# A change to a kernel

A Trainium2 kernel in raw Bass. Each change is traced through the code before it is run; then its result is given, and at the end why.

## The inputs

From the reference program:

~~~python
kernel_name = 'mk_audio_tower_d4_tok_audfeat256_r4_ff6eda'
~~~

The reference program's inputs, by name, type and shape:

~~~text
x: float32 [4, 750, 64]
L0_tok_w_real: float32 [64, 64, 16]
L0_tok_w_imag: float32 [64, 64, 16]
L0_tok_phases: float32 [16]
L0_attn_f_in_w: float32 [256, 64]
L0_attn_f_conv_w: float32 [128, 4]
L0_attn_f_conv_b: float32 [128]
L0_attn_f_xproj_w: float32 [36, 128]
L0_attn_f_dt_w: float32 [128, 4]
L0_attn_f_dt_b: float32 [128]
L0_attn_f_A_log: float32 [128, 16]
L0_attn_f_D: float32 [128]
L0_attn_f_out_w: float32 [64, 128]
L0_attn_b_in_w: float32 [256, 64]
L0_attn_b_conv_w: float32 [128, 4]
L0_attn_b_conv_b: float32 [128]
L0_attn_b_xproj_w: float32 [36, 128]
L0_attn_b_dt_w: float32 [128, 4]
L0_attn_b_dt_b: float32 [128]
L0_attn_b_A_log: float32 [128, 16]
L0_attn_b_D: float32 [128]
L0_attn_b_out_w: float32 [64, 128]
L0_ffn_Wq_pk: float32 [64, 512]
L0_ffn_pk_keys: float32 [2, 64, 8, 32]
L0_ffn_Wq: float32 [64, 512]
L0_ffn_keys_table: float32 [32768, 64]
L0_ffn_values_table: float32 [32768, 64]
L0_ffn_Wo: float32 [512, 64]
L1_attn_A: float32 [64]
L1_attn_B: float32 [64, 64]
L1_attn_C: float32 [64, 64]
L1_attn_h0: float32 [64]
L1_ffn_gamma: float32 [64]
L1_ffn_beta: float32 [64]
L1_ffn_Wr: float32 [64, 8]
L1_ffn_br: float32 [8]
L1_ffn_W1: float32 [8, 64, 128]
L1_ffn_b1: float32 [8, 128]
L1_ffn_W2: float32 [8, 128, 64]
L1_ffn_b2: float32 [8, 64]
L2_attn_wq: float32 [1024, 64]
L2_attn_wkv: float32 [128, 64]
L2_attn_wo: float32 [64, 1024]
L2_attn_q_norm_w: float32 [64]
L2_attn_k_norm_w: float32 [64]
L2_ffn_gate_w: float32 [64, 8]
L2_ffn_gate_b: float32 [8]
L2_ffn_w1: float32 [8, 64, 256]
L2_ffn_b1: float32 [8, 256]
L2_ffn_w2: float32 [8, 256, 64]
L2_ffn_b2: float32 [8, 64]
L3_attn_Wqk: float32 [128, 64]
L3_attn_Wv: float32 [64, 64]
L3_attn_Wpos: float32 [8, 3]
L3_attn_bpos: float32 [8]
L3_attn_Wproj: float32 [64, 64]
L3_attn_bproj: float32 [64]
L3_attn_gating: float32 [8]
L3_ffn_gate_w: float32 [64, 8]
L3_ffn_gate_b: float32 [8]
L3_ffn_W1: float32 [8, 64, 128]
L3_ffn_b1: float32 [8, 128]
L3_ffn_W2: float32 [8, 128, 64]
L3_ffn_b2: float32 [8, 64]
~~~

## The kernel

This version passes the check below. Parts that the changes do not touch are left out, as marked.

~~~python
import numpy as np
import concourse.bass as bass
from concourse import mybir
from concourse.alu_op_type import AluOpType as ALU
ACT = mybir.ActivationFunctionType
AX = mybir.AxisListType
F32 = mybir.dt.float32
BF16 = mybir.dt.bfloat16
U32 = mybir.dt.uint32
I32 = mybir.dt.int32
P = 128
B = 4
S_IN = 750
TAPS = 16
T = S_IN - TAPS + 1
NT = -(-T // P)
TP = NT * P
TAIL = T - (NT - 1) * P
TW = 736
D = 64
XC = TP + TAPS + 1
# ... lines 22 to 24 left out
DI, DS, DTR, DC = 128, 16, 4, 4
PH, NK, DK, TOPK = 8, 64, 32, 16
NKV = NK * NK
ROW = [TOPK // (a + 1) for a in range(TOPK)]
START = [sum(ROW[:a]) for a in range(TOPK)]
NCAND = sum(ROW)
GROUPS = [(a, ROW.count(ROW[a]), ROW[a]) for a in range(TOPK) if a == 0 or ROW[a] != ROW[a - 1]]
E = 8
CAP = -(-5 * B * T // (4 * E))
# ... lines 34 to 45 stand in the diff
    w |= {"pk_wq": (D, PH * D), "pk_wo": (P, 4 * D)}
    w |= {"ssm_A": (D, 1), "ssm_h0": (D, 1), "ssm_B": (D, D), "ssm_C": (D, D)}
    w |= {"gamma": (P, D), "beta": (P, D)}
    for m, f in (("m1", 128), ("m2", 256), ("m3", 128)):
        w |= {m + "_g": (D + 1, E), m + "_w1": (D, E * f), m + "_b1": (P, E * f // P), m + "_w2": (P, E * f // P * D),
# ... lines 51 to 57 stand in the diff
    return {"cv_r": (P, TAPS // 2 * D), "cv_i": (P, TAPS // 2 * D), "cv_ph": (P, TAPS // 2),
            "pk_q": (DK, 2 * PH * D), "pk_k": (DK, 2 * PH * NK)}
def columns(layout):
    at, place = 0, {}
    for name, (rows, cols) in layout.items():
        place[name] = (rows, at, cols)
        at += cols
    return place, at
class Core:
    def __init__(self, nc):
# ... lines 68 to 70 left out
        self.ps = nc.alloc_psum_tensor("psum", [P, 8, 512], F32)
        self.kept = {}
        self.last = None
        def sb(name, shape, dt=F32):
            return nc.alloc_sbuf_tensor(name, shape, dt)
# ... lines 76 to 88 left out
        self.yT = sb("normed_T", [D + 1, TP])
# ... lines 90 to 93 left out
        self.arena = sb("arena", [P, ARENA])
        self.at = 0
        self.kv = sb("gathered", [P, NT, 2, PH * D])
        self.poso = self.kv[:, :, :, :].rearrange("p t s n -> p (t s n)")[:, 0:B * NT * D].rearrange(
            "p (b t d) -> p b t d", b=B, t=NT)
        self.pv = sb("product_values", [P, NT, PH * D])
        n = NT * PH * TOPK
        self.idx, self.idx_next = sb("rows", [P, n], I32), sb("rows_next", [P, 2, n], I32)
        self.wgt, self.wgt_next = sb("row_weights", [P, n]), sb("row_weights_next", [P, 2, n])
        self.fetch = Fetch(self)
    def W(self, name):
        rows, at, cols = self.place[name]
        return self.w[0:rows, at:at + cols]
    def take(self, cols, rows=P, dt=F32):
        at = self.at
        self.at += cols
        assert self.at <= ARENA, (self.at, ARENA)
        v = self.arena[0:rows, at:at + cols]
        return v if dt == F32 else v.bitcast(dt)
    def free(self, at=0):
        self.at = at
    def sems(self, stage, names):
        if stage not in self.kept:
            self.kept[stage] = [self.nc.alloc_semaphore(f"{stage}_{n}") for n in names]
        return self.kept[stage]
# ... lines 119 to 125 left out
HALF = TOPK // 2
SLOTS = 4
LEAD = 2
class Fetch:
    def __init__(self, c):
        self.c = c
        self.rows = [c.nc.alloc_sbuf_tensor(f"fetched_{s}", [P, HALF, 2 * D], F32) for s in range(SLOTS)]
        self.part = c.nc.alloc_sbuf_tensor("fetched_sum", [P, 2 * D], F32)
        self.landed = [c.nc.alloc_semaphore(f"rows_landed_{s}") for s in range(SLOTS)]
        self.used, self.chain = c.nc.alloc_semaphore("rows_used"), c.nc.alloc_semaphore("rows_chain")
# ... lines 136 to 142 left out
    def limit(self):
        return min(self.total, self.eaten + LEAD) * HALF if self.active else 0
    def issue(self, pool, upto, most=1 << 30):
        c = self.c
        while self.active and self.started < upto and most:
            f, k = divmod(self.started, HALF)
            s = f % SLOTS
            if f >= SLOTS and k == 0:
                pool.wait_ge(self.used, f - SLOTS + 1)
            n = f // 2 * TOPK + f % 2 * HALF + k
            pool.indirect_dma_start(self.rows[s][:, k, :], None, self.table,
                                    bass.IndirectOffsetOnAxis(ap=c.idx[:, n:n + 1], axis=0)).then_inc(self.landed[s], 16)
            self.started += 1
            most -= 1
# ... lines 157 to 163 left out
    def link(self, dve, ins):
        self.links += 1
        ins.then_inc(self.chain, 1)
        dve.wait_ge(self.chain, self.links)
    def eat(self, dve):
# ... lines 169 to 177 left out
        nc.vector.tensor_reduce(part if f % 2 else o, rs, AX.X, ALU.add).then_inc(self.used, 1)
# ... lines 179 to 182 left out
    def finish(self):
# ... lines 184 to 186 left out
            def _(dve):
                while self.eaten < self.total:
                    self.eat(dve)
            @block.gpsimd
            def _(pool):
                c.clear(pool, c.last)
                self.issue(pool, self.total * HALF)
                for s in range(SLOTS):
                    pool.wait_ge(self.landed[s], 16 * HALF * (self.total // SLOTS))
        with c.nc.Block() as block:
            @block.gpsimd
            def _(pool):
                pool.dma_reset(range(self.landed[0].num, self.landed[-1].num + 1))
                pool.sem_clear(range(self.landed[0].num, self.chain.num + 1))
        c.last = None
        self.active = False
def linker(eng, sem, start=0):
    n = [start]
    def link(ins):
        n[0] += 1
        ins.then_inc(sem, 1)
        eng.wait_ge(sem, n[0])
    return link
def bc(ap, shape, axis):
    return ap.unsqueeze(axis).to_broadcast(shape)
def setup(c, weights, raw):
# ... lines 213 to 216 left out
    def R(name):
        rows, at, cols = place[name]
# ... lines 219 to 221 left out
    loaded, chain, trig, folded, anz, gz = c.sems("setup", ["loaded", "chain", "trig", "folded", "A", "gate"])
    with nc.Block() as block:
        @block.sync
        def _(sp):
            sp.dma_start(rw[:, :], raw).then_inc(loaded, 16)
            sp.dma_start(c.w[:, :], weights).then_inc(loaded, 16)
        @block.scalar
        def _(act):
            act.wait_ge(loaded, 32)
            for k, d in enumerate("fb"):
                act.activation(c.An[:, k, :], c.W(d + "_alog"), ACT.Exp).then_inc(anz, 1)
            act.activation(c.sg[:, :], c.W("ga_g"), ACT.Sigmoid).then_inc(gz, 1)
            act.wait_ge(trig, 1)
            act.activation(tr[2], tr[0], ACT.Sin, scale=TWO_PI).then_inc(trig, 1)
            act.activation(tr[3], tr[1], ACT.Sin, scale=TWO_PI).then_inc(trig, 1)
# ... lines 237 to 248 left out
            link(nc.vector.tensor_copy(c.bselb[:, :], c.W("bsel")))
# ... lines 250 to 268 left out
        def _(pe):
            pe.wait_ge(loaded, 32)
            for n in range(2 * PH):
                last = pe.matmul(c.ps[0:D, n // PH, n % PH * NK:(n % PH + 1) * NK], R("pk_q")[:, n * D:(n + 1) * D],
                                 R("pk_k")[:, n * NK:(n + 1) * NK], start=True, stop=True)
            last.then_inc(folded, 1)
    c.last = "setup"
TWO_PI = 6.283185307179586
ROUND = 12582912.0
def conv(c, x, b):
# ... lines 279 to 281 left out
    loaded, made = c.sems("conv", ["loaded", "made"])
    with nc.Block() as block:
        @block.sync
        def _(sp):
            sp.dma_start(xT[:, 0:XC - 1], x[bass.ds(b * P, P), :]).then_inc(loaded, 16)
        @block.tensor
        def _(pe):
            pe.wait_ge(loaded, 16)
            for i in range(NT):
                for m in range(TAPS // 2):
                    last = pe.matmul(c.ps[:, 0, i * D:(i + 1) * D], xT[:, i * P + 2 * m:(i + 1) * P + 2 * m],
                                     c.convw[:, m, :], start=(m == 0), stop=(m == TAPS // 2 - 1))
            last.then_inc(made, 1)
        @block.vector
        def _(dve):
            c.fetch.hook(dve, 8)
            c.fetch.hook(dve, 8)
            dve.wait_ge(made, 1)
            nc.vector.tensor_copy(c.h[:, :, :].rearrange("p t d -> p (t d)"), c.ps[:, 0, 0:NT * D])
        @block.gpsimd
        def _(pool):
            c.clear(pool, c.last)
            c.fetch.issue(pool, c.fetch.limit())
    c.last = "conv"
def norm(c, src, affine=None, stage="ln"):
    nc = c.nc
    chain, var, root, normed, turned = c.sems(stage, ["chain", "var", "root", "normed", "turned"])
# ... lines 309 to 311 left out
    with nc.Block() as block:
        @block.vector
        def _(dve):
# ... lines 315 to 320 left out
            nc.vector.tensor_scalar(v, s, 1.0 / D, LN_EPS, ALU.mult, ALU.add).then_inc(var, 1)
            dve.wait_ge(root, 1)
            link(nc.vector.reciprocal(r, std))
            if affine:
                link(nc.vector.tensor_tensor(c.y[:, :, :], c.y[:, :, :], bc(r, full, 2), ALU.mult))
                link(nc.vector.tensor_tensor(c.y[:, :, :], c.y[:, :, :], bc(affine[0], full, 1), ALU.mult))
                nc.vector.tensor_tensor(c.y[:, :, :], c.y[:, :, :], bc(affine[1], full, 1), ALU.add).then_inc(normed, 1)
# ... lines 328 to 331 left out
        def _(pe):
            pe.wait_ge(normed, 1)
            for i in range(NT):
                last = pe.transpose(c.ps[0:D, i // 4, i % 4 * P:(i % 4 + 1) * P], c.y[:, i, :], c.W("ident"))
                if i in (3, NT - 1):
                    last.then_inc(turned, 1)
        @block.scalar
        def _(act):
            act.wait_ge(var, 1)
            nc.scalar.activation(std, v, ACT.Sqrt).then_inc(root, 1)
            for k, (lo, hi) in enumerate(((0, 4), (4, NT))):
                act.wait_ge(turned, k + 1)
                nc.scalar.activation(c.yT[0:D, lo * P:hi * P], c.ps[0:D, k, 0:(hi - lo) * P], ACT.Copy)
        @block.gpsimd
        def _(pool):
            c.clear(pool, c.last)
            c.fetch.issue(pool, c.fetch.limit())
    c.last = stage
def mamba(c):
# ... lines 351 to 354 left out
    xc, sz, dt, dtx = (c.take(TW) for _ in range(4))
    bcb = c.take(TW // 2, 96, BF16)
    dA = [c.take(TW) for _ in range(2)]
    dBu = [c.take(TW) for _ in range(2)]
# ... lines 359 to 365 left out
    (chain, padded, projected, evacuated, convolved, activated, low, lowcopied, dtproj, soft, dtready,
     split, bready, cready, decay, inp, state, outp, summed, gated, aready, prod) = c.sems("mamba", [
# ... lines 368 to 370 left out
    def two(bank, rows=P):
        return c.ps[0:rows, bank:bank + 2, 0:H]
    def halves(v, rows=P):
        return v.rearrange("p (s n) -> p s n", s=2)
    sums = []
    with nc.Block() as block:
        @block.tensor
        def _(pe):
            for k, d in enumerate("fb"):
                if k:
                    pe.wait_ge(outp, DS)
# ... lines 382 to 414 left out
            pe.wait_ge(outp, 2 * DS)
# ... lines 416 to 421 left out
        def _(act):
            for k, d in enumerate("fb"):
# ... lines 424 to 427 left out
                nc.scalar.activation(halves(xin[:, DC - 1:]), two(0), ACT.Copy).then_inc(evacuated, 1)
                act.wait_ge(projected, 2 * k + 2)
                nc.scalar.activation(halves(sz), two(2), ACT.Silu).then_inc(activated, 1)
                act.wait_ge(convolved, 3 * k + 3)
                nc.scalar.activation(xc, v, ACT.Silu, bias=c.W(d + "_cb")).then_inc(activated, 1)
                act.wait_ge(low, k + 1)
                nc.scalar.activation(halves(dlow), two(4, DTR), ACT.Copy).then_inc(lowcopied, 1)
                act.wait_ge(dtproj, k + 1)
                nc.scalar.activation(halves(ea), two(0), ACT.Abs, bias=c.W(d + "_dtb")).then_inc(aready, 1)
                nc.scalar.activation(halves(eb), two(0), ACT.Relu, bias=c.W(d + "_dtb")).then_inc(soft, 1)
                act.wait_ge(aready, 3 * k + 1)
                nc.scalar.activation(ec, ea, ACT.Exp, scale=-1.0).then_inc(aready, 1)
                act.wait_ge(aready, 3 * k + 2)
                nc.scalar.activation(ed, ec, ACT.Ln, bias=1.0).then_inc(aready, 1)
                act.wait_ge(dtready, k + 1)
                for n in range(DS):
# ... lines 444 to 446 left out
                    nc.scalar.activation(dA[g % 2], dt, ACT.Exp, scale=c.An[:, k, n:n + 1]).then_inc(decay, 1)
        @block.vector
        def _(dve):
            link = linker(dve, chain)
            for k, d in enumerate("fb"):
# ... lines 452 to 459 left out
                for j in range(DC - 1):
                    nc.vector.scalar_tensor_tensor(out=v, in0=xin[:, j:j + TW], scalar=cw[:, j:j + 1], in1=v,
                                                   op0=ALU.mult, op1=ALU.add).then_inc(convolved, 1)
                    dve.wait_ge(convolved, 3 * k + j + 1)
                dve.wait_ge(low, k + 1)
                if k:
                    dve.wait_ge(cready, DS)
                link(nc.vector.tensor_copy(halves(bcb[0:32, :]), two(6, 32)))
                link(nc.vector.tensor_tensor(halves(r1), two(6, 32), halves(bcb[0:32, :]), ALU.subtract))
                link(nc.vector.tensor_copy(mid, r1))
                link(nc.vector.tensor_tensor(r2, r1, mid, ALU.subtract))
                link(nc.vector.tensor_copy(bcb[32:64, :], mid))
                nc.vector.tensor_copy(bcb[64:96, :], r2).then_inc(split, 1)
                dve.wait_ge(aready, 3 * k + 3)
                dve.wait_ge(soft, k + 1)
# ... lines 475 to 488 stand in the diff
                        dve.wait_ge(summed, (g - 2) // DS * (DS + 1) + (g - 2) % DS + 2)
                    nc.vector.tensor_tensor(halves(hc[g % 2]), halves(hs[g % 2]), two(o + 2), ALU.mult).then_inc(outp, 1)
                    sums.append((c.fetch.eaten * HALF, c.fetch.limit()))
                    c.fetch.hook(dve, 1.7)
            dve.wait_ge(prod, 1)
            hf = c.h[:, :, :].rearrange("p t d -> p (t d)")
            link(nc.vector.tensor_tensor(hf, hf, c.ps[:, 0, 0:NT * D], ALU.add))
            link(nc.vector.tensor_tensor(c.h[:, :, :], c.h[:, :, :], c.y[:, :, :], ALU.add))
        @block.gpsimd
        def _(pool):
            c.clear(pool, c.last)
            nc.gpsimd.memset(xin[:, 0:DC - 1], 0.0).then_inc(padded, 1)
            for k in range(2):
                nc.gpsimd.memset(yd[k][:, TW:TP], 0.0).then_inc(padded, 1)
            for k, d in enumerate("fb"):
# ... lines 504 to 506 left out
                for n in range(DS):
# ... lines 508 to 510 left out
                    pool.wait_ge(summed, k * (DS + 1) + n + 1)
                    nc.gpsimd.tensor_tensor(yacc, yacc, hc[g % 2], ALU.add).then_inc(summed, 1)
                    c.fetch.issue(pool, sums[g][1], most=2)
                pool.wait_ge(summed, (k + 1) * (DS + 1))
                nc.gpsimd.tensor_tensor(yd[k][:, 0:TW], yacc, sz, ALU.mult).then_inc(gated, 1)
            c.fetch.issue(pool, c.fetch.limit())
    c.last = "mamba"
def topk(c, b):
# ... lines 519 to 522 left out
    rest = c.take(2 * PH * NK).rearrange("p (s h k) -> p s h k", s=2, h=PH)
# ... lines 524 to 530 left out
    pos = c.take(PH * TOPK, dt=U32).rearrange("p (h k) -> p h k", h=PH)
# ... lines 532 to 536 left out
    chain, scored, copied, taken, shift, expd = c.sems("topk", ["chain", "scored", "copied", "taken", "shift", "exp"])
    def largest(dve, link, lists):
        for src, _, top, _ in lists:
# ... lines 540 to 542 left out
        for src, left, top, _ in lists:
# ... lines 544 to 546 left out
        for _, left, top, _ in lists:
# ... lines 548 to 555 left out
    with nc.Block() as block:
        @block.tensor
        def _(pe):
            for i in range(NT):
                if i >= 2:
                    pe.wait_ge(copied, i - 1)
                for s in range(2):
                    last = pe.matmul(c.ps[:, i % 2 * 2 + s, :], c.yT[0:D, i * P:(i + 1) * P],
                                     c.fold[:, s, :, :].rearrange("p h k -> p (h k)"), start=True, stop=True)
                last.then_inc(scored, 1)
        @block.scalar
        def _(act):
            for i in range(NT):
                act.wait_ge(scored, i + 1)
                if i >= 2:
                    act.wait_ge(taken, i - 1)
                nc.scalar.activation(sim[i % 2].rearrange("p (s n) -> p s n", s=2),
                                     c.ps[:, i % 2 * 2:i % 2 * 2 + 2, :], ACT.Copy).then_inc(copied, 1)
# ... lines 574 to 579 left out
        def _(dve):
            link = linker(dve, chain)
            nc.vector.tensor_copy(c.hall[:, one(b), :], c.h[:, :, :].rearrange("p t d -> p (t d)").unsqueeze(1))
            for i in range(NT):
                dve.wait_ge(copied, i + 1)
# ... lines 585 to 603 left out
                nc.vector.tensor_tensor(shifted, best, best[:, :, 0:1].to_broadcast([P, PH, TOPK]),
                                        ALU.subtract).then_inc(shift, 1)
# ... lines 606 to 623 left out
        def _(pool):
            c.clear(pool, c.last)
            c.fetch.issue(pool, c.fetch.limit())
    c.last = "topk"
def pk_project(c, kv, q, kT):
    nc = c.nc
    made, copied = c.sems("pkp", ["made", "copied"])
    n_units = 2 * (PH // 2) + 2 * (PH // 2)
    with nc.Block() as block:
        @block.tensor
        def _(pe):
            u = 0
            for hp in range(PH // 2):
                for s in range(2):
                    if u >= 4:
                        pe.wait_ge(copied, u - 3)
                    pe.matmul(c.ps[:, u % 4, 0:TP // 2], c.W("pk_wq")[:, hp * P:(hp + 1) * P],
                              c.yT[0:D, s * TP // 2:(s + 1) * TP // 2], start=True, stop=True).then_inc(made, 1)
                    u += 1
            for hp in range(PH // 2):
                for s in range(2):
                    pe.wait_ge(copied, u - 3)
# ... lines 646 to 648 left out
                    last.then_inc(made, 1)
                    u += 1
        @block.scalar
        def _(act):
            for u in range(n_units):
                act.wait_ge(made, u + 1)
                hp, s = u % 8 // 2, u % 2
                dst = (q[:, s * NT // 2:(s + 1) * NT // 2, hp, :] if u < 8 else
                       kT[:, hp, s * TP // 2:(s + 1) * TP // 2].rearrange("p (t n) -> p t n", n=P))
                nc.scalar.activation(dst, c.ps[:, u % 4, 0:TP // 2].rearrange("p (t n) -> p t n", n=P), ACT.Copy,
                                     scale=(float(D) ** -0.5 if u < 8 else 1.0)).then_inc(copied, 1)
        @block.vector
        def _(dve):
            nc.vector.tensor_copy(c.pv[:, :, :], c.kv[:, :, 1, :])
        @block.gpsimd
        def _(pool):
            c.clear(pool, c.last)
            c.fetch.issue(pool, c.fetch.limit())
    c.last = "pkp"
def attention(c, heads, span, q, k, v, dv, out, masks=None, rowscale=None, finish=None, pos=None):
    nc = c.nc
    at = c.at
    wide = max(min(span(j)[1] * P, T) - span(j)[0] * P for j in range(NT))
    wide = -(-wide // P) * P
    units = [(j, h) for j in range(NT) for h in range(heads)]
# ... lines 674 to 678 left out
    lin = [c.take(wide) for _ in range(2)] if pos else None
# ... lines 680 to 682 left out
    chain, scored, biased, expd, tready, copy_a, copy_v, summed, normed, linear, lift, back = c.sems(
# ... lines 684 to 691 left out
    def cols(j):
        t0, t1 = span(j)
        return min(t1 * P, T) - t0 * P
# ... lines 695 to 706 left out
    def rows(t):
        return min(P, T - t * P)
    with nc.Block() as block:
        @block.tensor
        def _(pe):
            def scores(u):
# ... lines 713 to 727 left out
                last.then_inc(scored, 1)
# ... lines 729 to 770 left out
        def copy(eng, n):
# ... lines 772 to 775 left out
            parts = [(a, b, P)] if rows(b - 1) == P else [(a, b - 1, P), (b - 1, b, rows(b - 1))]
            ins = None
            for x, y, r in parts:
# ... lines 779 to 781 left out
                if n % 2 == 0:
                    ins = nc.scalar.activation(dst, src, ACT.Copy)
                else:
                    ins = nc.vector.tensor_copy(dst, src)
            ins.then_inc((copy_a, copy_v)[n % 2], 1)
        @block.scalar
        def _(act):
            def lift_sums(j):
                act.wait_ge(summed, of[(j + 1) * heads - 1][-1] + 1)
# ... lines 791 to 803 stand in the diff
                nc.scalar.activation(probs[u % 2][:, 0:w], sc[u % 2][:, 0:w] if pos else S(u, w), ACT.Exp,
                                     bias=nb[:, u:u + 1], scale=rowscale(h, j) if rowscale else 1.0,
                                     accum_out=zs[:, u:u + 1]).then_inc(expd, 1)
                if u:
                    for n in of[u - 1]:
                        if n % 2 == 0:
# ... lines 810 to 817 left out
        def _(dve):
# ... lines 819 to 829 left out
            for u, (j, h) in enumerate(units):
                w = cols(j)
                if pos:
                    dve.wait_ge(linear, u + 1)
                    if u >= 2:
                        dve.wait_ge(expd, u - 1)
                    nc.vector.scalar_tensor_tensor(out=sc[u % 2][:, 0:w], in0=pos.dist2(j), scalar=pos.w2(h),
                                                   in1=lin[u % 2][:, 0:w], op0=ALU.mult, op1=ALU.add).then_inc(scored, 1)
                dve.wait_ge(scored, u + 1)
# ... lines 839 to 842 left out
                else:
                    nc.vector.tensor_reduce(nb[:, u:u + 1], src, AX.X, ALU.max, negate=True).then_inc(biased, 1)
# ... lines 845 to 856 left out
        def _(pool):
            c.clear(pool, c.last)
            c.fetch.issue(pool, c.fetch.limit())
    c.last = "attention"
    c.free(at)
def project(c, src, weight, chunks, bias=None):
    nc = c.nc
    at = c.at
    width = src.shape[2] // chunks
    turned = [c.take(4 * P) for _ in range(2)]
    chain, tready, copied, done = c.sems("project", ["chain", "turned", "copied", "done"])
# ... lines 868 to 871 left out
    with nc.Block() as block:
        @block.tensor
        def _(pe):
            def product(n):
                i, a, b = groups[n]
                pe.wait_ge(copied, n + 1)
# ... lines 878 to 881 left out
            for n, (i, a, b) in enumerate(groups):
                if n >= 2:
                    pe.wait_ge(copied, n - 1)
# ... lines 885 to 892 left out
        def _(act):
            for n, (i, a, b) in enumerate(groups):
                act.wait_ge(tready, n + 1)
                if n >= 2:
                    act.wait_ge(done, n - 1)
                nc.scalar.activation(turned[n % 2][0:width, 0:(b - a) * P], c.ps[0:width, n % 2, 0:(b - a) * P],
                                     ACT.Copy).then_inc(copied, 1)
        @block.vector
        def _(dve):
            link = linker(dve, chain)
            if bias is not None:
                link(nc.vector.tensor_tensor(c.h[:, :, :], c.h[:, :, :], bc(bias, [P, NT, D], 1), ALU.add))
            for _ in groups:
                c.fetch.hook(dve, 1.6)
            dve.wait_ge(done, len(groups))
            hf = c.h[:, :, :].rearrange("p t d -> p (t d)")
            nc.vector.tensor_tensor(hf, hf, c.ps[:, 7, 0:NT * D], ALU.add)
        @block.gpsimd
        def _(pool):
            c.clear(pool, c.last)
            c.fetch.issue(pool, c.fetch.limit())
    c.last = "project"
    c.free(at)
def ssm(c):
# ... lines 917 to 919 left out
    made, ran, out, zero = c.sems("ssm", ["made", "ran", "out", "zero"])
    with nc.Block() as block:
        @block.tensor
        def _(pe):
            for s in range(2):
                last = pe.matmul(c.ps[0:D, s, 0:TW // 2], c.W("ssm_B"), c.yT[0:D, s * (TW // 2):(s + 1) * (TW // 2)],
                                 start=True, stop=True)
            last.then_inc(made, 1)
            pe.wait_ge(ran, 2)
            pe.wait_ge(zero, 1)
            for i in range(NT):
                last = pe.matmul(c.ps[:, 2, i * D:(i + 1) * D], st[:, i * P:(i + 1) * P], c.W("ssm_C"),
                                 start=True, stop=True)
            last.then_inc(out, 1)
        @block.vector
        def _(dve):
            dve.wait_ge(made, 1)
            a = c.W("ssm_A").to_broadcast([D, TW // 2])
            nc.vector.tensor_tensor_scan(st[:, 0:TW // 2], a, c.ps[0:D, 0, 0:TW // 2], c.W("ssm_h0"), ALU.mult,
                                         ALU.add).then_inc(ran, 1)
            dve.wait_ge(ran, 1)
            nc.vector.tensor_tensor_scan(st[:, TW // 2:TW], a, c.ps[0:D, 1, 0:TW // 2],
                                         st[:, TW // 2 - 1:TW // 2], ALU.mult, ALU.add).then_inc(ran, 1)
            dve.wait_ge(out, 1)
            hf = c.h[:, :, :].rearrange("p t d -> p (t d)")
            nc.vector.tensor_tensor(hf, hf, c.ps[:, 2, 0:NT * D], ALU.add)
        @block.gpsimd
        def _(pool):
            c.clear(pool, c.last)
            nc.gpsimd.memset(st[:, TW:TP], 0.0).then_inc(zero, 1)
            c.fetch.issue(pool, c.fetch.limit())
    c.last = "ssm"
def experts(c, m, kind, func, nf):
    nc = c.nc
    c.free()
    HB = TP // 2
# ... lines 956 to 966 left out
    chain, gated, h1, act_done, downed, yused, sh, exd, hot, counted = c.sems(
# ... lines 968 to 971 left out
    with nc.Block() as block:
# ... lines 973 to 1010 left out
        def _(act):
# ... lines 1012 to 1016 left out
            for n, (e, f) in enumerate(steps):
# ... lines 1018 to 1021 left out
                nc.scalar.activation(hid[n % 3].rearrange("p (s n) -> p s n", s=2),
                                     c.ps[:, n % 2 * 2:n % 2 * 2 + 2, 0:HB], func, bias=b1).then_inc(act_done, 1)
        @block.vector
        def _(dve):
# ... lines 1026 to 1031 left out
            else:
                link(nc.vector.tensor_reduce(s1, lg, AX.X, ALU.max))
                nc.vector.tensor_tensor(t8, lg, bc(s1, full8, 2), ALU.subtract).then_inc(sh, 1)
# ... lines 1035 to 1047 left out
            if kind == "capacity":
                nc.vector.tensor_tensor(eq0, eq0, bc(c.W("valid"), full8, 2), ALU.mult).then_inc(hot, 1)
# ... lines 1050 to 1062 left out
            else:
                link(nc.vector.tensor_tensor(eq1, iota, bc(topf[:, :, 1], full8, 2), ALU.is_equal))
                if kind == "top2_logits":
                    nc.vector.tensor_tensor(s1, top[:, :, 1], top[:, :, 0], ALU.subtract).then_inc(sh, 1)
# ... lines 1067 to 1070 left out
                    w0, w1 = s4, s3
                else:
                    w0, w1 = top[:, :, 0], top[:, :, 1]
# ... lines 1074 to 1100 left out
        def _(pool):
            c.clear(pool, c.last)
            c.fetch.issue(pool, c.fetch.limit())
    c.last = m
def rotary(c, q, kT, v, rs):
    nc = c.nc
    at = c.at
    HB = TP // 2
# ... lines 1109 to 1111 left out
    chain, made, prod, rot, sqd, vready, normq, root, summed = c.sems(
        "rotary", ["chain", "made", "products", "rotated", "squared", "v", "square_sums", "root", "means"])
    units = [(hp, s) for hp in range(QH // 2 + 1) for s in range(2)]
    NQ = QH // 2
    def halves(v):
        return v.rearrange("p (t n) -> p t n", n=P)
# ... lines 1118 to 1120 left out
    with nc.Block() as block:
        @block.tensor
        def _(pe):
# ... lines 1124 to 1138 left out
            for u, (hp, s) in enumerate(units):
# ... lines 1140 to 1145 left out
                pe.matmul(c.ps[:, 2 * (u % 3) + 1, 0:HB], ws, x, start=True, stop=True).then_inc(made, 1)
                if u >= 2 and units[u - 2][0] < NQ:
                    squares(u - 2)
            pe.wait_ge(prod, 2 * len(units))
# ... lines 1150 to 1165 left out
        def _(dve):
            link = linker(dve, chain)
            for u, (hp, s) in enumerate(units):
                dve.wait_ge(made, u + 1)
                nc.vector.tensor_tensor(dst(hp, s), halves(c.ps[:, 2 * (u % 3), 0:HB]),
                                        halves(c.W("cos")[:, s * HB:(s + 1) * HB]), ALU.mult).then_inc(prod, 1)
                nc.vector.tensor_tensor(tmp[u % 2], halves(c.ps[:, 2 * (u % 3) + 1, 0:HB]),
                                        halves(c.W("sin")[:, s * HB:(s + 1) * HB]), ALU.mult).then_inc(prod, 1)
                dve.wait_ge(prod, 2 * u + 2)
                nc.vector.tensor_tensor(dst(hp, s), dst(hp, s), tmp[u % 2], ALU.add).then_inc(rot, 1)
                c.fetch.hook(dve, 4.0)
            dve.wait_ge(normq, len(units))
            nc.vector.tensor_scalar(ssq, c.ps[:, 6, 0:NT * QH], 1.0 / D, RMS_EPS, ALU.mult, ALU.add).then_inc(summed, 1)
            nc.vector.tensor_scalar(rk.rearrange("p (s n) -> p s n", s=2), c.ps[:, 0:2, 0:HB], 1.0 / D, RMS_EPS,
                                    ALU.mult, ALU.add).then_inc(summed, 1)
# ... lines 1181 to 1186 left out
        def _(pool):
            c.clear(pool, c.last)
            c.fetch.issue(pool, c.fetch.limit())
            c.fetch.issue(pool, c.fetch.limit())
    c.last = "rotary"
    c.free(at)
def gated_value(c, b):
    nc = c.nc
    (made,) = c.sems("gv", ["made"])
    with nc.Block() as block:
        @block.tensor
        def _(pe):
            for i in range(NT):
                last = pe.matmul(c.ps[:, 0, i * D:(i + 1) * D], c.yT[0:D, i * P:(i + 1) * P], c.W("ga_v"),
                                 start=True, stop=True)
            last.then_inc(made, 1)
        @block.vector
        def _(dve):
            nc.vector.tensor_copy(c.hall[:, one(b), :], c.h[:, :, :].rearrange("p t d -> p (t d)").unsqueeze(1))
            dve.wait_ge(made, 1)
            nc.vector.tensor_copy(c.vall[:, :, :, one(b), :].rearrange("p t h b d -> p (t h) (b d)"),
                                  c.ps[:, 0, 0:NT * D].rearrange("p (n d) -> p n d", d=GD))
        @block.gpsimd
        def _(pool):
            c.clear(pool, c.last)
            c.fetch.issue(pool, c.fetch.limit())
    c.last = "gv"
class Distances:
    def __init__(self, c, dist, dist2, bias):
        self.c, self.t, self.t2, self.bias = c, dist, dist2, bias
    def dist(self, j):
        return self.t[:, DOFF - j * P:DOFF - j * P + T]
    def dist2(self, j):
        return self.t2[:, DOFF - j * P:DOFF - j * P + T]
    def w0(self, h):
        return self.c.W("ga_wpos")[:, 3 * h:3 * h + 1]
    def w2(self, h):
        return self.c.W("ga_wpos")[:, 3 * h + 2:3 * h + 3]
    def b(self, h):
        return self.bias[:, h:h + 1]
# ... lines 1227 to 1232 stand in the diff
        @block.sync
        def _(sp):
            sp.dma_start(t, dist).then_inc(loaded, 16)
# ... lines 1236 to 1241 stand in the diff
            link(nc.vector.scalar_tensor_tensor(out=bias, in0=w[:, :, 1], scalar=0.0, in1=c.W("ga_bpos"),
                                                op0=ALU.mult, op1=ALU.add))
        @block.gpsimd
        def _(pool):
            c.clear(pool, c.last)
            c.fetch.issue(pool, c.fetch.limit())
    c.last = "dist"
    def finish(j, z, rz, o, link):
        link(nc.vector.tensor_tensor(a, rz, c.sg[:, :], ALU.mult))
        link(nc.vector.tensor_tensor(c.poss[:, j, :], a, z, ALU.mult))
        shape = [P, GH, B, GD]
        return nc.vector.tensor_tensor(c.poso[:, :, j, :].rearrange("p b (h d) -> p h b d", h=GH),
                                       o.rearrange("p (h b d) -> p h b d", h=GH, b=B),
                                       a.unsqueeze(2).unsqueeze(3).to_broadcast(shape), ALU.mult)
    attention(c, GH, lambda j: (0, NT), None, None,
              lambda h, t: c.vall[0:min(P, T - t * P), t, h, :, :].rearrange("p b d -> p (b d)"), B * GD, None,
              finish=finish, pos=Distances(c, t, t2, bias))
def gated_load(c, b, pcur, v, also_clear):
    nc = c.nc
    with nc.Block() as block:
        @block.vector
        def _(dve):
            nc.vector.tensor_copy(c.h[:, :, :].rearrange("p t d -> p (t d)").unsqueeze(1), c.hall[:, one(b), :])
            nc.vector.tensor_copy(pcur.rearrange("p t d -> p (t d)"),
                                  c.poso[:, one(b), :, :].rearrange("p b t d -> p (b t d)"))
            nc.vector.memset(v, 0.0)
        @block.gpsimd
        def _(pool):
            c.clear(pool, c.last, *also_clear)
            c.fetch.issue(pool, c.fetch.limit())
# ... lines 1272 to 1307 stand in the diff
    full = (NT - 1) * P
    with nc.Block() as block:
        @block.sync
        def _(sp):
            o = out[one(b), 0:full, :].rearrange("b (t p) d -> p (b t) d", p=P)
            sp.dma_start(o, c.h[:, 0:NT - 1, :]).then_inc(stored, 16)
            sp.dma_start(out[one(b), full:T, :].rearrange("b p d -> (b p) d"), c.h[0:TAIL, NT - 1, :]).then_inc(stored, 16)
            sp.wait_ge(stored, 32)
        @block.gpsimd
        def _(pool):
            c.clear(pool, c.last)
            c.fetch.issue(pool, c.fetch.limit())
    c.last = "store"
def swap(c, rows=None, load=None):
# ... lines 1322 to 1324 left out
        def _(dve):
            if load is not None:
                nc.vector.tensor_copy(c.h[:, :, :].rearrange("p t d -> p (t d)").unsqueeze(1), c.hall[:, one(load), :])
            if rows is not None:
                nc.vector.tensor_copy(c.idx[:, :].unsqueeze(1), c.idx_next[:, one(rows), :])
                nc.vector.tensor_copy(c.wgt[:, :].unsqueeze(1), c.wgt_next[:, one(rows), :])
        @block.gpsimd
        def _(pool):
            c.clear(pool, c.last)
    c.last = None
# ... lines 1335 to 1340 left out
def back(c, b, fetch=None):
# ... lines 1342 to 1381 left out
def audio_tower(nc, x, weights, raw, dist, table, out, stop=99, dump=None):
# ... lines 1383 to 1386 left out
    swap(c, rows=0)
# ... lines 1388 to 1391 left out
    swap(c, rows=1, load=0)
    back(c, 0, fetch=lambda: gather(8.6))
    front(c, x, 3)
    c.fetch.finish()
    with nc.Fori(2, B) as b:
        swap(c, rows=b - 2, load=b - 1)
        back(c, b - 1, fetch=lambda: gather(6.6))
        c.fetch.finish()
    swap(c, load=B - 1)
    back(c, B - 1)
# ... lines 1402 to 1409 stand in the diff
        part, wsum, rsum = c.take(GH), c.take(GH), c.take(GH)
        at = c.at
        c.sems("store", ["stored"])
        gated_load(c, b, pcur, v, ("store",))
        norm(c, c.h[:, :, :])
        gated_project(c, q, k, v)
        def finish(j, z, rz, sums, link):
            shape = [P, GH, GD]
            oj = o[:, j, :].rearrange("p (h d) -> p h d", h=GH)
            link(nc.vector.tensor_tensor(part, rz, c.omg[:, :], ALU.mult))
            link(nc.vector.tensor_tensor(wsum, part, z, ALU.mult))
            link(nc.vector.tensor_tensor(wsum, wsum, c.poss[:, j, :], ALU.add))
            link(nc.vector.reciprocal(rsum, wsum))
# ... lines 1423 to 1432 stand in the diff
        experts(c, "m3", "top2_probs", ACT.Gelu, 1)
        store(c, out, b)
def shape_constants():
    p = np.arange(P)
    big = np.float32(-1e30)
    q, k = p[:, None], p[None, :]
    freqs = np.float32(10000.0) ** (np.float32(-2.0) * np.arange(D // 2, dtype=np.float32) / np.float32(D))
    theta = np.arange(TP, dtype=np.float32)[None, :] * freqs.astype(np.float32)[:, None]
    cos, sin = np.cos(theta), np.sin(theta)
    sgn = np.stack([-sin, sin], axis=1).reshape(D, TP)
    valid = np.ones((P, NT), np.float32)
    valid[TAIL:, NT - 1] = 0
    bsel = np.concatenate([np.eye(32, dtype=np.float32)] * 3)
    return {
        "ident": np.eye(P), "cos": np.tile(np.repeat(cos, 2, axis=0), (2, 1)), "sin": np.tile(sgn, (2, 1)),
        "masks": np.concatenate([np.where(k < q, big, 0), np.where(k > q, big, 0)], axis=1),
# ... lines 1449 to 1455 stand in the diff
    a = np.zeros((P, total), np.float32)
    for name, (rows, at, cols) in place.items():
        a[0:rows, at:at + cols] = np.asarray(parts[name], np.float32).reshape(rows, cols)
    return a
def lay_out(n):
    w = shape_constants()
    col = lambda a: np.asarray(a).reshape(-1, 1)
    wide = lambda a: np.broadcast_to(np.asarray(a).reshape(1, -1), (P, np.asarray(a).size))
    for d in "fb":
        g = lambda s: np.asarray(n[f"L0_attn_{d}_{s}"])
# ... lines 1466 to 1475 left out
    for m, pre, names in (("m1", "L1_ffn_", ("Wr", "br", "W1", "b1", "W2", "b2")),
                          ("m2", "L2_ffn_", ("gate_w", "gate_b", "w1", "b1", "w2", "b2")),
                          ("m3", "L3_ffn_", ("gate_w", "gate_b", "W1", "b1", "W2", "b2"))):
        gw, gb, w1, b1, w2, b2 = (np.asarray(n[pre + s]) for s in names)
        f = w1.shape[2]
        w |= {m + "_g": np.concatenate([gw, gb[None]]), m + "_w1": w1.transpose(1, 0, 2),
              m + "_b1": b1.reshape(E, f // P, P).transpose(2, 1, 0),
              m + "_w2": w2.reshape(E, f // P, P, D).transpose(2, 1, 0, 3), m + "_b2": b2.reshape(1, -1)}
    wq, wkv, wo = (np.asarray(n["L2_attn_" + s]) for s in ("wq", "wkv", "wo"))
    swap = lambda a: a.reshape(-1, 2, D)[:, ::-1].reshape(-1, D)
    twice = lambda a: np.concatenate([a, a])
    wk, wv = wkv[:D], wkv[D:]
    w |= {"wa_q": wq.T, "wa_qs": swap(wq).T, "wa_k": twice(wk).T, "wa_ks": twice(swap(wk)).T, "wa_v": wv.T,
# ... lines 1489 to 1499 stand in the diff
    ph = np.asarray(n["L0_tok_phases"]).reshape(TAPS // 2, 2)
    pq = np.asarray(n["L0_ffn_Wq_pk"]).reshape(D, 2 * PH, DK).transpose(2, 1, 0)
    pk = np.asarray(n["L0_ffn_pk_keys"]).transpose(3, 0, 2, 1)
    raw = {"cv_r": taps(n["L0_tok_w_real"]), "cv_i": taps(n["L0_tok_w_imag"]), "cv_ph": np.repeat(ph.T, D, axis=0),
           "pk_q": pq, "pk_k": pk}
    x = np.asarray(n["x"])
    xp = np.zeros((B, 2, D, XC - 1), np.float32)
    xp[:, 0, :, :S_IN] = x.transpose(0, 2, 1)
    xp[:, 1, :, :S_IN - 1] = x.transpose(0, 2, 1)[:, :, 1:]
    dist = (np.arange(DCOLS)[None, :] - DOFF - np.arange(P)[:, None]).astype(np.float32)
    table = np.concatenate([np.asarray(n["L0_ffn_keys_table"]), np.asarray(n["L0_ffn_values_table"])], axis=1)
    return {"x": xp.reshape(B * P, XC - 1), "weights": packed(weight_layout(), w), "raw": packed(setup_layout(), raw),
            "dist": dist, "table": table}
# ... lines 1513 to 1522 left out
~~~

## The check

Each version is built for the chip and then run in the instruction-level simulator with its race detector on. The run must end, and the outputs must be finite and agree with the reference within bounds. A version can fail by a data race, a semaphore race, a deadlock, NaN or inf, wrong values, a read of memory that it has not written, or a refusal by the build. The simulator fills memory that was never written with NaN and refuses most reads of bytes that still belong to an earlier tile.

## Change 1, to the kernel above

~~~diff
--- before.py
+++ after.py
@@ -34,12 +34,14 @@
 QH, WINDOW = 16, 128
 RMS_EPS = 1.1920929e-07
 GH, GD = 8, 8
+SPLIT = 3
+GK = SPLIT * 32
 DOFF = (NT - 1) * P
 DCOLS = DOFF + T
 def weight_layout():
     w = {"ident": (P, P), "cos": (P, TP), "sin": (P, TP), "masks": (P, 2 * P), "blockones": (P, P),
          "ones": (P, P), "tri": (P, P), "iota": (P, 64), "headoff": (P, PH * TOPK), "valid": (P, NT),
-         "bsel": (96, 32)}
+         "bsel": (96, 32), "parts": (P, SPLIT)}
     for d in "fb":
         w |= {d + "_in": (D, 2 * DI), d + "_cw": (DI, DC), d + "_cb": (DI, 1), d + "_xp": (DI, DTR + 2 * DS),
               d + "_dtw": (DTR, DI), d + "_dtb": (DI, 1), d + "_alog": (DI, DS), d + "_D": (DI, 1), d + "_out": (DI, D)}
@@ -51,7 +53,7 @@
               m + "_b2": (1, E * D)}
     w |= {"wa_q": (D, QH * D), "wa_qs": (D, QH * D), "wa_k": (D, P), "wa_ks": (D, P), "wa_v": (D, D),
           "wa_qn": (P, 1), "wa_kn": (P, 1), "wa_o": (P, QH * D * D // P)}
-    w |= {"ga_q": (D, 2 * P), "ga_k": (D, 2 * P), "ga_v": (D, D), "ga_wpos": (P, GH * 3), "ga_bpos": (P, GH),
+    w |= {"ga_q": (D, D), "ga_k": (D, D), "ga_v": (D, D), "ga_wpos": (P, GH * 3), "ga_bpos": (P, GH),
           "ga_g": (P, GH), "ga_o": (D, D), "ga_ob": (P, D)}
     return w
 def setup_layout():
@@ -475,14 +477,18 @@
                 nc.vector.tensor_tensor(dt, eb, ed, ALU.add).then_inc(dtready, 1)
                 dve.wait_ge(dtready, k + 1)
                 link(nc.vector.tensor_tensor(dtx, dt, xc, ALU.mult))
+                def state_input(g):
+                    dve.wait_ge(bready, g + 1)
+                    nc.vector.tensor_tensor(halves(dBu[g % 2]), halves(dtx), two(4 * (g % 2)), ALU.mult).then_inc(inp, 1)
+                state_input(k * DS)
                 for n in range(DS):
                     g = k * DS + n
                     o = 4 * (g % 2)
-                    dve.wait_ge(bready, g + 1)
-                    nc.vector.tensor_tensor(halves(dBu[g % 2]), halves(dtx), two(o), ALU.mult).then_inc(inp, 1)
                     dve.wait_ge(decay, g + 1)
                     dve.wait_ge(inp, g + 1)
                     nc.vector.tensor_tensor_scan(hs[g % 2], dA[g % 2], dBu[g % 2], 0.0, ALU.mult, ALU.add).then_inc(state, 1)
+                    if n + 1 < DS:
+                        state_input(g + 1)
                     dve.wait_ge(cready, g + 1)
                     dve.wait_ge(state, g + 1)
                     if g >= 2:
@@ -791,13 +797,18 @@
                 if j:
                     act.wait_ge(back, j)
                 nc.scalar.activation(lifted, O(j), ACT.Copy).then_inc(lift, 1)
+            def line(u):
+                j, h = units[u]
+                if u >= 2:
+                    act.wait_ge(scored, u - 1)
+                nc.scalar.activation(lin[u % 2][:, 0:cols(j)], pos.dist(j), ACT.Identity, scale=pos.w0(h),
+                                     bias=pos.b(h)).then_inc(linear, 1)
+            if pos:
+                line(0)
             for u, (j, h) in enumerate(units):
                 w = cols(j)
-                if pos:
-                    if u >= 2:
-                        act.wait_ge(scored, u - 1)
-                    nc.scalar.activation(lin[u % 2][:, 0:w], pos.dist(j), ACT.Identity, scale=pos.w0(h),
-                                         bias=pos.b(h)).then_inc(linear, 1)
+                if pos and u + 1 < len(units):
+                    line(u + 1)
                 act.wait_ge(biased, u + 1)
                 if u >= 2:
                     act.wait_ge(tready, of[u - 2][-1] + 1)
@@ -1227,6 +1238,8 @@
 def positional(c, dist):
     nc = c.nc
     c.free()
+    c.repeated = [c.fetch.rows[s][0:D, :, :].rearrange("p k n -> p (k n)")[:, 0:GH * GK].rearrange(
+        "p (h r) -> p h r", h=GH) for s in range(2)]
     t, t2, bias, a = c.take(DCOLS), c.take(DCOLS), c.take(GH), c.take(GH)
     loaded, chain = c.sems("dist", ["loaded", "chain"])
     with nc.Block() as block:
@@ -1236,6 +1249,10 @@
         @block.vector
         def _(dve):
             link = linker(dve, chain)
+            for s in range(2):
+                w = c.W("ga_k" if s else "ga_q").rearrange("p (h d) -> p h d", d=GD)
+                for n in range(GK // GD):
+                    nc.vector.tensor_copy(c.repeated[s][:, :, n * GD:(n + 1) * GD], w)
             dve.wait_ge(loaded, 16)
             link(nc.vector.tensor_tensor(t2, t, t, ALU.mult))
             w = c.W("ga_wpos").rearrange("p (h k) -> p h k", k=3)
@@ -1272,36 +1289,87 @@
     c.last = None
 def gated_project(c, q, k, v):
     nc = c.nc
-    made, copied = c.sems("gp", ["made", "copied"])
+    at = c.at
+    made, first, rest, second, whole, chain = c.sems("gp", ["made", "first", "rest", "second", "whole", "chain"])
     HB = TP // 2
+    r = [c.take(TP, GK) for _ in range(2)]
+    a1, a2 = ([c.take(TP // 2, GK, BF16) for _ in range(2)] for _ in range(2))
+    a3 = c.take(TP // 2, GK, BF16)
+    units = [(h, s) for h in range(GH) for s in range(2)]
+    scale = (float(GD) ** -0.5, 1.0)
+    mask = [c.W("parts")[0:GK, m:m + 1] for m in range(SPLIT)]
+    def X(u):
+        return c.ps[0:GK, u % 3 * 2:u % 3 * 2 + 2, 0:HB]
+    def halves(x):
+        return x.rearrange("p (s n) -> p s n", s=2)
+    def one_part(u):
+        h, s = units[u]
+        return q[:, h, :] if s == 0 else a1[u // 2 % 2]
     with nc.Block() as block:
         @block.tensor
         def _(pe):
-            for u in range(8):
-                g, s = u // 2 % 2, u % 2
-                if u >= 4:
-                    pe.wait_ge(copied, u - 3)
-                pe.matmul(c.ps[:, u % 4, 0:HB], c.W("ga_q" if u < 4 else "ga_k")[:, g * P:(g + 1) * P],
-                          c.yT[0:D, s * HB:(s + 1) * HB], start=True, stop=True).then_inc(made, 1)
             for i in range(NT):
-                last = pe.matmul(c.ps[:, 4, i * D:(i + 1) * D], c.yT[0:D, i * P:(i + 1) * P], c.W("ga_v"),
+                last = pe.matmul(c.ps[:, 6, i * D:(i + 1) * D], c.yT[0:D, i * P:(i + 1) * P], c.W("ga_v"),
                                  start=True, stop=True)
             last.then_inc(made, 1)
+            for u, (h, s) in enumerate(units):
+                if u >= 3:
+                    pe.wait_ge(rest, u - 2)
+                w = c.repeated[s][:, h, :]
+                for n in range(2):
+                    last = pe.matmul(X(u)[:, n, :], w, c.yT[0:D, n * HB:(n + 1) * HB], start=True, stop=True)
+                last.then_inc(made, 1)
         @block.scalar
         def _(act):
-            for u in range(8):
-                g, s = u // 2 % 2, u % 2
-                act.wait_ge(made, u + 1)
-                nc.scalar.activation((q if u < 4 else k)[:, g, s * HB:(s + 1) * HB], c.ps[:, u % 4, 0:HB], ACT.Copy,
-                                     scale=(float(GD) ** -0.5 if u < 4 else 1.0)).then_inc(copied, 1)
-            act.wait_ge(made, 9)
+            def parts(u):
+                h, s = units[u]
+                act.wait_ge(rest, u + 1)
+                if u >= 2:
+                    act.wait_ge(whole, u - 1)
+                if s == 0:
+                    nc.scalar.activation(q[32:64, h, :], r[u % 2][32:64, :], ACT.Copy).then_inc(second, 1)
+                else:
+                    nc.scalar.activation(k[:, h, :], a1[u // 2 % 2], ACT.Copy, scale=mask[0]).then_inc(second, 1)
+                nc.scalar.activation(a2[u % 2], r[u % 2], ACT.Copy).then_inc(second, 1)
+            act.wait_ge(made, 1)
             nc.scalar.activation(v.rearrange("p t (h r) -> p (t h) r", r=32)[:, :, 0:GD],
-                                 c.ps[:, 4, 0:NT * D].rearrange("p (n d) -> p n d", d=GD), ACT.Copy)
+                                 c.ps[:, 6, 0:NT * D].rearrange("p (n d) -> p n d", d=GD), ACT.Copy)
+            for u, (h, s) in enumerate(units):
+                act.wait_ge(made, u + 2)
+                if s and u >= 4:
+                    act.wait_ge(whole, u - 3)
+                nc.scalar.activation(halves(one_part(u)), X(u), ACT.Copy, scale=scale[s]).then_inc(first, 1)
+                if u:
+                    parts(u - 1)
+            parts(len(units) - 1)
+        @block.vector
+        def _(dve):
+            link = linker(dve, chain)
+            def join(u):
+                h, s = units[u]
+                dve.wait_ge(second, 2 * u + 2)
+                if s == 0:
+                    nc.vector.tensor_tensor(q[64:96, h, :], r[u % 2][64:96, :], a2[u % 2][64:96, :],
+                                            ALU.subtract).then_inc(whole, 1)
+                else:
+                    kh = k[:, h, :]
+                    link(nc.vector.tensor_tensor(a3, r[u % 2], a2[u % 2], ALU.subtract))
+                    link(nc.vector.scalar_tensor_tensor(out=kh, in0=a2[u % 2], scalar=mask[1], in1=kh,
+                                                        op0=ALU.mult, op1=ALU.add))
+                    nc.vector.scalar_tensor_tensor(out=kh, in0=a3, scalar=mask[2], in1=kh,
+                                                   op0=ALU.mult, op1=ALU.add).then_inc(whole, 1)
+            for u, (h, s) in enumerate(units):
+                dve.wait_ge(first, u + 1)
+                nc.vector.scalar_tensor_tensor(out=halves(r[u % 2]), in0=X(u), scalar=scale[s],
+                                               in1=halves(one_part(u)), op0=ALU.mult, op1=ALU.subtract).then_inc(rest, 1)
+                if u:
+                    join(u - 1)
+            join(len(units) - 1)
         @block.gpsimd
         def _(pool):
             c.clear(pool, c.last)
-            c.fetch.issue(pool, c.fetch.limit())
     c.last = "gp"
+    c.free(at)
 def store(c, out, b):
     nc = c.nc
     (stored,) = c.sems("store", ["stored"])
@@ -1402,8 +1470,10 @@
     positional(c, dist)
     with nc.Fori(0, B) as b:
         c.free()
-        q = c.take(2 * TP).rearrange("p (g n) -> p g n", g=2)
-        k = c.take(2 * TP).rearrange("p (g n) -> p g n", g=2)
+        halfway = B * NT * D
+        q, k = (a[0:GK, at:at + GH * TP // 2].bitcast(BF16).rearrange("p (h n) -> p h n", h=GH) for a, at in (
+            (c.pv[:, :, :].rearrange("p t n -> p (t n)"), 0),
+            (c.kv[:, :, :, :].rearrange("p t s n -> p (t s n)"), halfway)))
         v = c.take(NT * GH * 32).rearrange("p (t n) -> p t n", t=NT)
         o = c.take(NT * D).rearrange("p (t d) -> p t d", d=D)
         pcur = c.take(NT * D).rearrange("p (t d) -> p t d", d=D)
@@ -1423,10 +1493,9 @@
             link(nc.vector.tensor_tensor(oj, sums.rearrange("p (h r) -> p h r", h=GH)[:, :, 0:GD], bc(part, shape, 2), ALU.mult))
             link(nc.vector.tensor_tensor(o[:, j, :], o[:, j, :], pcur[:, j, :], ALU.add))
             return nc.vector.tensor_tensor(oj, oj, bc(rsum, shape, 2), ALU.mult)
-        rows = lambda h: slice(h % 4 * 32, h % 4 * 32 + GD)
         attention(c, GH, lambda j: (0, NT),
-                  lambda h, j: q[rows(h), h // 4, j * P:(j + 1) * P],
-                  lambda h, lo, hi: k[rows(h), h // 4, lo:hi],
+                  lambda h, j: q[:, h, j * P:(j + 1) * P],
+                  lambda h, lo, hi: k[:, h, lo:hi],
                   lambda h, t: v[0:min(P, T - t * P), t, h * 32:(h + 1) * 32], 32, o, finish=finish)
         project(c, o, lambda m: c.W("ga_o"), 1, bias=c.W("ga_ob"))
         norm(c, c.h[:, :, :])
@@ -1449,7 +1518,7 @@
         "blockones": (q // D == k // D), "ones": np.ones((P, P)), "tri": (q <= k),
         "iota": np.broadcast_to(np.arange(64), (P, 64)),
         "headoff": np.broadcast_to(np.repeat(np.arange(PH) * NKV, TOPK), (P, PH * TOPK)),
-        "valid": valid, "bsel": bsel,
+        "valid": valid, "bsel": bsel, "parts": (p[:, None] % 32 // GD == np.arange(SPLIT)),
     }
 def packed(layout, parts):
     place, total = columns(layout)
@@ -1489,11 +1558,7 @@
           "wa_qn": col(twice(np.asarray(n["L2_attn_q_norm_w"]))), "wa_kn": col(twice(np.asarray(n["L2_attn_k_norm_w"]))),
           "wa_o": rows128(wo.T)}
     wqk = np.asarray(n["L3_attn_Wqk"])
-    def spread(a):
-        o = np.zeros((GH, 32, D), np.float32)
-        o[:, :GD] = a.reshape(GH, GD, D)
-        return o.reshape(2 * P, D).T
-    w |= {"ga_q": spread(wqk[:D]), "ga_k": spread(wqk[D:]), "ga_v": np.asarray(n["L3_attn_Wv"]).T,
+    w |= {"ga_q": wqk[:D].T, "ga_k": wqk[D:].T, "ga_v": np.asarray(n["L3_attn_Wv"]).T,
           "ga_wpos": wide(n["L3_attn_Wpos"]), "ga_bpos": wide(n["L3_attn_bpos"]), "ga_g": wide(n["L3_attn_gating"]),
           "ga_o": np.asarray(n["L3_attn_Wproj"]).T, "ga_ob": wide(n["L3_attn_bproj"])}
     taps = lambda a: np.asarray(a).reshape(D, D, TAPS // 2, 2).transpose(3, 1, 2, 0)
~~~

### Trace

1. The hunks in order.
 - Constants: `SPLIT = 3`, `GK = 96`.
 - Layout: `parts` is added; `ga_q` and `ga_k` shrink from 256 to 64 columns.
 - `mamba` DVE: the `dBu` product moves one trip ahead, with `bready`, `inp` and `dBu[g % 2]`.
 - `attention` ACT: `line(u)` runs one unit ahead, with `linear`, `scored` and `lin`.
 - `positional`: `c.repeated` views `fetch.rows[0..1]`, filled by 24 DVE copies.
 - `gated_project`: rewritten over banks 0 to 6, with six semaphores, arena scratch and a DVE program.
 - `audio_tower`: q and k move into `c.pv` and `c.kv`, in bf16.
 - Attention lambdas, `shape_constants` and `lay_out` follow.

2. Sizes. T = 735, NT = 6, TP = 768.
 - `c.pv` has 6·512 = 3072 fp32 columns. q takes 8·768/2 = 3072, an exact fit.
 - `c.kv` has 6144 columns. `poso` occupies 0 to 1535; k occupies 1536 to 4607. `poso` is still read by `gated_load` for every b and does not overlap.
 - `c.repeated` needs 8·96 = 768 of the 8·128 = 1024 columns in a fetch slot.
 - Weights shrink by 381 columns. The arena loses 3072 for q and k; `gated_project` takes 1536 + 768 + 768 + 384 = 3456 and gives it back with `c.free(at)`. The `ARENA` total is not printed. `attention` takes its own buffers from the same level later, so the two scratch sets do not add.

3. `mamba`. Does the early product overwrite a live `dBu`? At trip g, `state_input(g + 1)` writes `dBu[(g+1) % 2]`, last read by scan g−1. Trip g−1 ran `dve.wait_ge(state, g)`, which is that scan's completion. For g = 0 no earlier scan reads it. At k = 1, `state_input(16)` writes slot 0, read by scan 14, waited for in trip 14. `if n + 1 < DS` stops at 15, so `inp` counts 16 per direction, and `wait_ge(inp, g + 1)` keeps its number. Closed.

4. Can the early wait hang? At trip g, DVE waits `bready` ≥ g + 2 before it makes `outp` g. PE would have to need `outp` g for B of g + 1. The B product uses banks 4·(g % 2) onward, so g + 1 reuses the banks of g − 1, whose `inp` and `outp` are issued earlier. The PE waits stand in left-out lines. The printed bank alternation gives no need for `outp` g.

5. `line(u + 1)`. At u = 1, `line(2)` writes `lin[0]` after `scored` ≥ 1, the increment of the DVE instruction that read `lin[0]` for unit 0. At a middle u it waits `scored` ≥ u, which is unit u − 1, the last reader of that slot. DVE's unit u − 1 needs `expd` ≥ u − 2, from Exp of unit u − 3, which ACT issued earlier. At the last u, the guard skips the call. `linear` stays one per unit. No cycle.

6. `c.repeated`. Are the fetch slots still in use? The `Fori(2, B)` body ends in `c.fetch.finish()`, which waits for all landed rows and sets `active = False`; the final `back` has no fetch. The copies read `[64, 8, 8]` of `ga_q` and `ga_k`, loaded in `setup`, and 96/8 = 12 copies per side fill all 96 columns. The first reader is PE in a later block.

7. `gated_project`, PE. `made` is 1 after the v product in bank 6, then u + 2 after unit u. X(u) uses banks 0–1, 2–3, 4–5, each matmul 384 fp32 columns in one bank, 96 partitions. Unit 3 reuses banks 0–1 after `rest` ≥ 1. That DVE instruction waited `first` ≥ 1, so both readers are done. ACT reads X(u) before DVE does, again through `first`. No two engines meet in a bank. Each product is `start=True, stop=True`, so the bit clearing by `first_mm` that the Trainium skill's PSUM page describes harms no partial sum.

8. The handshake for the first units. ACT: v, first 0, first 1, parts 0, first 2, parts 1. DVE: rest 0, rest 1, join 0, rest 2, join 1. Parts 0 needs `rest` ≥ 1, available after first 0. Join 0 needs `second` ≥ 2, from parts 0. Parts 2 needs `whole` ≥ 1, from join 0. First 5 needs `whole` ≥ 2: join 1 follows rest 2 and needs `second` ≥ 4 from parts 1, issued long before. At the end, parts 15 waits `rest` ≥ 16 and `whole` ≥ 14, then join 15 waits `second` ≥ 32. No cycle.

9. Buffer reuse. `a1[0]` is written at u = 1 and u = 5; `whole` ≥ 2 covers the reads of unit 1. `a2[u % 2]` is rewritten after `whole` ≥ u − 1, which is join u − 2. `r[u % 2]` is rewritten by rest u + 2 after join u, which waited for ACT's reads of r. Join u itself reads r on DVE: for s = 0 no wait stands between `q[64:96...]` and rest u + 2. Is that a race? It is write after read, on one engine. The Trainium skill's VectorE page says the next operation does not start until the pipe empties, with exceptions, and its warning concerns reading after writing. Both operands start: join at quadrant 2, rest at quadrant 0, which is its held condition, so rest starts only when earlier Vector instructions have finished. Closed for this pair. The odd units link the reading `a3` subtraction.

10. Same-engine reads after writes in join: `a3` and the first `kh` update are linked; `chain` reaches 16 through `linker`. ACT's k copy and `a2` come through `second`. The q rows 32–63 and 64–95 are overwritten only after `rest` u has read them.

11. Operand legality. `q[32:64]` from `r[32:64]` and `q[64:96]` from rows 64–95 start at quadrants, 32 rows long; both SBUF inputs share one quadrant. PSUM enters as one input. `ACT.Copy` with `scale=mask[0]` is a `[96, 1]` pointer scale; the skill's ScalarE page allows per-partition scale for ACTIVATE. `Copy` has its own operand handling on the table page, so a builder objection is a small remaining risk.

12. Values. Every row of X holds head dim r % 8. q rows: block 0 the first bf16 part, block 1 the second, block 2 the third. The mask `p % 32 // 8 == m` gives k its first, second and third part in rows 0–7, 8–15, 16–23 of each block, zero in 24–31. The 96-row product is (q1+q2+q3)·(k1+k2+k3), about fp32. The masks are disjoint, so the bf16 additions are exact. q keeps the 8^-0.5 scale in part and residue alike; k uses 1.0.

13. Initialisation and clears. q and k are written whole for each b. `c.sems("gp", …)` keeps six semaphores, and `attention` clears `gp` as `c.last`. The removed `fetch.issue` was a no-op, as `limit()` gives 0 when inactive.

14. No fault is found. The riskiest new access is the overwrite of `r[u % 2]` by rest u + 2, closed for ACT by `dve.wait_ge(second, 2 * u + 2)` and for DVE by step 9. The remaining doubts are the unseen PE waits in `mamba` and the pointer scale on Copy. The forecast is a pass.

Verdict before the run: it passes the check (chance of passing: 82 in 100).

### Result

The version failed with a data race.

~~~text
RaceCondition: Single-core race (core 0)
WRITE(arena) without proper synchronization with prior op READ(arena) which is DVE instruction #7707, but this WRITE is only synchronized with DVE instructions through #7705.
Prior Instruction I-34422 : DVE TensorTensor wait:S[gp_second]>=2 out=[dt.bfloat16@product_values_set+393216:[[6144, 32], [1, 768]]] in=[dt.float32@arena_set+784664:[[12224, 32], [1, 768]], dt.bfloat16@arena_set+1573936:[[24448, 32], [1, 768]]] op=AluOpType.subtract  update:S[gp_whole]++1
Current Instruction I-34424 : DVE TensorScalarPtr wait:S[gp_first]>=3 out=[dt.float32@arena_set+2328:[[12224, 96], [1, 768]]] in=[dt.float32@psum_set+2048:[[4096, 96], [512, 2], [1, 384]], 0.3535533905932738, dt.bfloat16@product_values_set+768:[[6144, 96], [1, 768]]] op0=AluOpType.mult reverse0=False op1=AluOpType.subtract reverse1=False apply_transpose=False is_tensor_scalar_addr=False is_scalar_tensor_tensor=True is_tensor_tensor_scan=False negate_second_output=False  update:S[gp_rest]++1
~~~

## Trying a fix

The message pairs two DVE instructions of `gated_project`. The prior one, #7707, waits `gp_second` ≥ 2: it is `join(0)`, reading rows 64 to 95 of `r[0]` for `q[64:96]` and raising `whole`. The current one waits `gp_first` ≥ 3: it is rest 2, rewriting all 96 rows of `r[0]`. DVE issues rest 0, rest 1, join 0, rest 2. No wait between the last two covers join 0, so the known order ends at #7705. The change's `dve.wait_ge(first, u + 1)` stands alone; step 9 saw the pair but trusted hardware holding. Every even unit from 0 to 12 repeats it. The repair can supply completion of join u − 2 before rest u. `whole` counts that as u − 1, so one wait before the rest serves all units.

~~~diff
--- before.py
+++ after.py
@@ -1361,4 +1361,6 @@
             for u, (h, s) in enumerate(units):
                 dve.wait_ge(first, u + 1)
+                if u >= 2:
+                    dve.wait_ge(whole, u - 1)
                 nc.vector.scalar_tensor_tensor(out=halves(r[u % 2]), in0=X(u), scalar=scale[s],
                                                in1=halves(one_part(u)), op0=ALU.mult, op1=ALU.subtract).then_inc(rest, 1)
~~~

Before rest u, joins 0 to u − 2 have been issued and each raises `whole` once, so `whole` ≥ u − 1 is reachable without anything later and orders the last read of `r[u % 2]` before its overwrite. No count or space changes. ACT keeps its waits on `whole`. The remaining risk is a fault in the later bf16 attention or its values, which this stop hid; a pass is the likelier outcome. Chance of passing: 86 in 100.

The patched version passed the check.

The pass confirms that join u − 2's increment of `whole`, awaited before rest u, removes the race; the patched version was not run on a chip. It cures the fault that the check reports, by an order that rests on a semaphore and no longer on the engine's holding. Odd units already had their read of `r` covered by the link on `a3`, so there the wait also holds rest u for the last `kh` update.

## Why change 1 failed

The deciding rule, which the message bears out: between a DVE read and a later DVE overwrite of the same bytes the checker wants a wait that covers the read or an explicit drain; queue order does not count. Before the change `gated_project` had no DVE program and no `r`.

On trn2 the Trainium skill's VectorE model would hold rest 2, whose output quadrant differs from the last one, until the read finished; so likely only the checker objects.

The trace in hindsight. Step 9 went wrong. It found the exact pair, "for s = 0 no wait stands between `q[64:96...]` and rest u + 2", then closed it with the VectorE page's held condition. That is a statement about silicon. The check is a race detector, and it was assumed without checking that the detector credits it. The printed code gave a hint and no proof: `link` waits follow many dependent DVE instructions, though most of them guard a read after a write. Step 9 was right about the odd units; there the link on the `a3` subtraction is the very wait the even units lack. Step 14 repeated the false closure by resting "for DVE" on step 9. Step 8's sequence stands, and already lists join 0 directly before rest 2. Step 5's `lin` reuse and step 3's `dBu` reuse did rest on semaphores; the patched version leaves those lines unchanged and passed.

To carry over. When a double-buffered slot is read and then overwritten by the same DVE queue, look before the overwrite for an explicit drain or for a semaphore wait that covers the reader: on its own increment or on that of a later compute instruction of the same queue, directly or through another engine that waited for it; a pipeline-drain or held-start argument about the chip does not satisfy this race detector.
